# A change to a kernel

A Trainium2 kernel in raw Bass. Each change is traced through the code before it is run; then its result is given, and at the end why.

## The inputs

The reference program's inputs, by name, type and shape:

~~~text
x: float32 [100000, 128]
src: int32 [50000]
dst: int32 [50000]
edge_weight: float32 [50000]
L0_gnn_W: float32 [128, 128]
L0_gnn_b: float32 [128]
L1_gnn_W_self: float32 [128, 128]
L1_gnn_b_self: float32 [128]
L1_gnn_W_nei: float32 [128, 128]
L1_gnn_b_nei: float32 [128]
L2_gnn_W1: float32 [128, 128]
L2_gnn_W2: float32 [128, 128]
L3_gnn_Wg: float32 [256, 128]
L3_gnn_bg: float32 [128]
L3_gnn_Ws: float32 [128, 128]
L3_gnn_bs: float32 [128]
L3_gnn_Wr: float32 [128, 128]
L3_gnn_br: float32 [128]
~~~

## The kernel

This version passes the check below. Parts that the changes do not touch are left out, as marked.

~~~python
from contextlib import ExitStack
import numpy as np
import concourse.bass as bass
from concourse import mybir
F32 = mybir.dt.float32
BF16 = mybir.dt.bfloat16
I32 = mybir.dt.int32
ALU = mybir.AluOpType
ACT = mybir.ActivationFunctionType
AX = mybir.AxisListType
P = 128
NODES = 100000
EDGES = 50000
EPS = 1e-5
WIN = 160
NW = 4
BATCH = WIN * NW
NT = BATCH // P
BATCHES = -(-NODES // BATCH)
PADDED = BATCHES * BATCH
TAIL = NODES - (BATCHES - 1) * BATCH
CAP = 125
EROWS = EDGES // CAP
COLS = 400
HALO = CAP
SPAN = COLS + 2 * HALO
WINDOWS = 640
GROUPS = WINDOWS // P
HI = WINDOWS // 32
SLOTS = 4
ROW = P + 3
INV, NMEAN, NMI = P, P + 1, P + 2
PARAMS = 20
SRC, DST, LOC, DEG, EWT = 0, 4, 8, 12, 16
TILES = EDGES // CAP
TRASH = PADDED
SUM = P + 1
NOWHERE = -4096.0
def settle(eng, moved):
    eng.sem_inc(moved, 1)
class Batch:
    def __init__(self, i, c):
        self.i, self.c = i, c
        self.n = SLOTS * i + c
        self.slot = c % SLOTS
        self.lap = i + c // SLOTS
    def back(self, k):
        return Batch(self.i, self.c - k)
    @property
    def before(self):
        return isinstance(self.n, int) and self.n < 0
    @property
    def real(self):
        return not isinstance(self.n, int) or 0 <= self.n < BATCHES
class Event:
    def __init__(self, sem, layers, moved):
        self.sem, self.layers, self.moved = sem, layers, moved
    def wait(self, eng, layer, b):
        if not b.before:
            base = BATCHES * sum(l < layer for l in self.layers)
            eng.wait_ge(self.sem, base + b.n + 1)
            if eng.engine == mybir.EngineType.SP and not isinstance(b.n, int):
                settle(eng, self.moved)
class Landed:
    def __init__(self, sems, per, moved):
        self.sems, self.per, self.moved = sems, per, moved
    def wait(self, eng, layer, b):
        if not b.before:
            laps = len(range(b.slot, BATCHES, SLOTS))
            base = sum(v for l, v in self.per.items() if l < layer) * laps
            eng.wait_ge(self.sems[b.slot], base + self.per[layer] * (b.lap + 1))
            if eng.engine == mybir.EngineType.SP and not isinstance(b.n, int):
                settle(eng, self.moved)
    def all(self, eng, layer):
        for s in range(SLOTS):
            last = Batch(0, range(s, BATCHES, SLOTS)[-1])
            last.slot, last.lap = s, last.n // SLOTS
            self.wait(eng, layer, last)
def steps(eng, depth, body):
    first = -(-depth // SLOTS) + 1
    last = (BATCHES - 1) // SLOTS
    for i in range(first):
        for u in range(SLOTS):
            body(Batch(i, u))
    with eng.Fori(first, last) as i:
        for u in range(SLOTS):
            body(Batch(i, u))
    for t in range(last * SLOTS, BATCHES + depth):
        body(Batch(t // SLOTS, t % SLOTS))
def build(nc, x, src, dst, edge_weight, W0, b0, W_self, b_self, W_nei, b_nei, W1, W2,
# ... lines 91 to 93 left out
    with ctx:
        def sem(name):
            return ctx.enter_context(nc.semaphore(name))
        def sb(name, shape, dt=F32, of=ctx):
            return of.enter_context(nc.sbuf_tensor(name, shape, dt))
        def dram(name, shape, dt=F32):
            return nc.dram_tensor(name, shape, dt, kind="Internal").ap()
        nodes = [x, dram("x1", [PADDED, ROW]), dram("x2", [PADDED, ROW]), dram("x3", [PADDED, ROW])]
        sums = dram("sums", [PADDED + P, SUM])
        inv_dram = dram("inv_dram", [EDGES])
        low_dram = dram("low_dram", [WINDOWS])
        ident = sb("ident", [P, P])
        iota_win = sb("iota_win", [P, NW, WIN])
        iota_pair = sb("iota_pair", [P, NW, 2 * P])
        params = sb("params", [P, BATCHES + 3, PARAMS], I32)
        flag = sb("flag", [1, 1], I32)
        g_earlier = sb("g_earlier", [CAP, CAP])
        g_trash = sb("g_trash", [CAP, 1])
        g_ones = sb("g_ones", [CAP, CAP])
        g_msg = sb("g_msg", [CAP, SUM])
        g_zero = sb("g_zero", [P, NT * SUM])
        edges = sb("edges", [CAP, COLS, 3], I32)
# ... lines 116 to 128 left out
        biase = sb("biase", [3, 4, P], BF16)
        def pre(name, shape, dt=F32):
            return sb(name, shape, dt, early)
        dst_halo = pre("dst_halo", [CAP, SPAN], I32)
# ... lines 133 to 138 left out
        falls = pre("falls", [CAP, COLS])
        bad = pre("bad", [CAP, 1])
        wid = pre("wid", [CAP, COLS], I32)
        wid_hi = pre("wid_hi", [CAP, COLS], I32)
        wid_lo = pre("wid_lo", [CAP, COLS], I32)
        iota32 = pre("iota32", [CAP, 32])
        is_hi = pre("is_hi", [CAP, COLS, HI], BF16)
        is_lo = pre("is_lo", [CAP, COLS, 32], BF16)
        count = pre("count", [HI, 32])
        upto = pre("upto", [HI, 32])
        low = pre("low", [HI, 32])
        over = pre("over", [HI, 32])
        bad_hi = pre("bad_hi", [HI, 1])
        rows_up = pre("rows_up", [HI, HI])
        ones_col = pre("ones_col", [P, 1])
# ... lines 154 to 164 left out
        table = pre("table", [P, 4, GROUPS, CAP])
# ... lines 166 to 171 left out
        b_hi = pre("b_hi", [3, 6, P], BF16)
        b_mid = pre("b_mid", [3, 6, P], BF16)
        b_lo = pre("b_lo", [3, 6, P], BF16)
        b_r1 = pre("b_r1", [3, 6, P])
        b_r2 = pre("b_r2", [3, 6, P])
        b_mix = pre("b_mix", [3, 2, 6, P])
        src_raw = pre("src_raw", [CAP, COLS], I32)
        ew_raw = pre("ew_raw", [CAP, COLS], I32)
        early.close()
        ep = sb("ep", [P, SLOTS, PARAMS], I32)
        rows = sb("rows", [P, SLOTS, 2 * NW, ROW])
        xn = sb("xn", [P, SLOTS, NT, ROW])
        xo = sb("xo", [P, SLOTS, NT, ROW])
        xh = sb("xh", [P, SLOTS, NT, P])
        sel = sb("sel", [P, SLOTS, NW * 2 * P])
        msg = sb("msg", [P, SLOTS, NW, P])
        scale = sb("scale", [P, SLOTS, NW])
# ... lines 189 to 213 left out
        g_mean = sb("g_mean", [P, NT, P])
        ps_e = ctx.enter_context(nc.psum_tensor("ps_e", [P, 1024], F32))
        ps_t = ctx.enter_context(nc.psum_tensor("ps_t", [P, 1024], F32))
        ps_o = ctx.enter_context(nc.psum_tensor("ps_o", [P, 2, 1024], F32))
        joined = sem("joined")
        moved = sem("moved")
        ALL = (0, 1, 3)
        def ev(name, layers=ALL):
            return Event(sem(name), [l for l in layers if l in ALL], moved)
        def landed(name, per):
            return Landed([sem(f"{name}{s}") for s in range(SLOTS)], {l: v for l, v in per.items() if l in ALL}, moved)
        ep_in = landed("ep_in", {l: 16 for l in ALL})
        gathered = landed("gathered", {0: 64, 1: 64, 2: 64, 3: 128})
# ... lines 227 to 286 left out
        gn_step = sem("gn_step")
        def join(eng, k):
            eng.drain().then_inc(joined, 1)
            eng.wait_ge(joined, 5 * k)
# ... lines 291 to 307 left out
        p_rank = sem("p_rank")
        p_wt = sem("p_wt")
        p_wtc = sem("p_wtc")
        p_tab = sem("p_tab")
        p_tabt = sem("p_tabt")
        p_tabc = sem("p_tabc")
        p_step = sem("p_step")
        dst_rows = dst.rearrange("(p c) -> p c", c=COLS)
        edge_rows = [src.rearrange("(r c) -> r c", c=CAP), dst.rearrange("(r c) -> r c", c=CAP),
                     edge_weight.rearrange("(r c) -> r c", c=CAP), inv_dram.rearrange("(r c) -> r c", c=CAP)]
        def sp_prepare(sp):
            sp.dma_start(dst_halo[:, HALO:HALO + COLS], dst_rows).then_inc(p_dst[0], 16)
            sp.wait_ge(p_halo, 1)
            sp.dma_start(dst_halo[1:CAP, 0:HALO], dst_rows[0:CAP - 1, COLS - HALO:COLS]).then_inc(p_dst[1], 16)
            sp.dma_start(dst_halo[0:CAP - 1, HALO + COLS:SPAN], dst_rows[1:CAP, 0:HALO]).then_inc(p_dst[2], 16)
            sp.dma_start(src_raw[:], src.rearrange("(p c) -> p c", c=COLS)).then_inc(p_raw, 16)
            sp.dma_start(ew_raw[:], edge_weight.bitcast(I32).rearrange("(p c) -> p c", c=COLS)).then_inc(p_raw, 16)
            for k, w in enumerate((W0, W_self, W_nei)):
                sp.dma_start(w_raw[:, k, :], w).then_inc(p_w, 16)
# ... lines 327 to 340 left out
            sp.wait_ge(p_lowd, 16)
            with nc.allow_non_contiguous_dma(reason="640 words once"):
                sp.dma_start(low_w[:], low_dram.rearrange("(g p) -> p g", p=P)).then_inc(p_lowin, 16)
            sp.wait_ge(p_lowin, 16)
            sp.wait_ge(p_invd, 16)
            sp.wait_ge(p_w, 16 * 27)
        def pool_prepare(pool):
            g = nc.gpsimd
            g.memset(ident[:], 0.0).then_inc(p_pool, 1)
            pool.wait_ge(p_pool, 1)
            g.affine_select(out=ident[:], in_=ident[:], compare_op=ALU.not_equal, fill=1.0, base=0,
                            pattern=[[-1, P]], channel_multiplier=1).then_inc(p_pool, 1)
            g.iota(iota_win[:], pattern=[[0, NW], [1, WIN]], base=0, channel_multiplier=0,
                   allow_small_or_imprecise_dtypes=True).then_inc(p_pool, 1)
            g.iota(iota_pair[:], pattern=[[P - WIN, NW], [1, 2 * P]], base=0, channel_multiplier=0,
                   allow_small_or_imprecise_dtypes=True).then_inc(p_pool, 1)
            g.iota(iota32[:], pattern=[[1, 32]], base=0, channel_multiplier=0,
                   allow_small_or_imprecise_dtypes=True).then_inc(p_pool, 1)
            g.iota(iota_slot[:], pattern=[[1, CAP]], base=0, channel_multiplier=0,
                   allow_small_or_imprecise_dtypes=True).then_inc(p_pool, 1)
            g.iota(win_base[:], pattern=[[WIN, WINDOWS]], base=0, channel_multiplier=0,
                   allow_small_or_imprecise_dtypes=True).then_inc(p_pool, 1)
            g.memset(rows_up[:], 1.0).then_inc(p_pool, 1)
            g.iota(g_trash[:], pattern=[[0, 1]], base=TRASH, channel_multiplier=1,
                   allow_small_or_imprecise_dtypes=True).then_inc(p_pool, 1)
            g.memset(g_earlier[:], 1.0).then_inc(p_pool, 1)
            pool.wait_ge(p_pool, 10)
            g.affine_select(out=g_earlier[:], in_=g_earlier[:], compare_op=ALU.is_gt, fill=0.0, base=0,
                            pattern=[[-1, CAP]], channel_multiplier=1).then_inc(p_pool, 1)
            g.affine_select(out=rows_up[:], in_=rows_up[:], compare_op=ALU.is_gt, fill=0.0, base=0,
                            pattern=[[1, HI]], channel_multiplier=-1).then_inc(p_pool, 1)
            pool.wait_ge(p_rows, 1)
            for f in range(3):
                to = fetched_i[:, f] if f < 2 else fetched_f[:, 0]
                for k, at in enumerate((row0, row1)):
                    for q in range(GROUPS):
                        g.indirect_dma_start(to[:, k, q, :], None, edge_rows[f], bass.IndirectOffsetOnAxis(
                            ap=at[:, q:q + 1], axis=0)).then_inc(p_fetch, 16)
            pool.wait_ge(p_invd, 16)
            for k, at in enumerate((row0, row1)):
                for q in range(GROUPS):
                    g.indirect_dma_start(fetched_f[:, 1, k, q, :], None, edge_rows[3], bass.IndirectOffsetOnAxis(
                        ap=at[:, q:q + 1], axis=0)).then_inc(p_fetch, 16)
        def act_prepare(act):
            pass
        def pe_prepare(pe):
            pe.wait_ge(p_pool, 12)
            pe.wait_ge(p_w, 16 * 27)
            for k in range(3):
                mm = pe.transpose(ps_t[:, k * P:(k + 1) * P], w_raw[:, k, :], ident[:])
            mm.then_inc(p_wt, 1)
            pe.wait_ge(p_onehot, 2)
            for c in range(COLS):
                mm = pe.matmul(ps_o[0:HI, 0, 0:32], is_hi[:, c, :], is_lo[:, c, :], start=(c == 0), stop=(c == COLS - 1))
            mm.then_inc(p_count, 1)
            pe.wait_ge(p_upto, 1)
            pe.matmul(ps_o[0:HI, 1, 0:1], rows_up[:], upto[:, 31:32], start=True, stop=True).then_inc(p_rank, 1)
            pe.wait_ge(p_upto, 2)
            pe.matmul(ps_o[0:1, 1, 512:513], bad[:], ones_col[0:CAP, :], start=True, stop=False)
            pe.matmul(ps_o[0:1, 1, 512:513], bad_hi[:], ones_col[0:HI, :], start=False, stop=True).then_inc(p_rank, 1)
            for f in range(4):
                pe.wait_ge(p_tab, f + 1)
                if f:
                    pe.wait_ge(p_tabc, f)
                for q in range(GROUPS):
                    mm = pe.transpose(ps_t[0:CAP, q * P:(q + 1) * P], table[:, f, q, :], ident[:])
                mm.then_inc(p_tabt, 1)
        def dve_prepare(dve):
            v = nc.vector
            n = [0]
            def done(ins):
                n[0] += 1
                ins.then_inc(p_step, 1)
                dve.wait_ge(p_step, n[0])
            v.memset(dst_halo[:, 0:HALO], -1)
            v.memset(dst_halo[:, HALO + COLS:SPAN], 1 << 20).then_inc(p_halo, 1)
            v.memset(eps_col[:], EPS)
            v.memset(ones3[:], 1.0)
            v.memset(ones_col[:], 1.0)
            v.memset(same[:], 0.0)
            v.memset(params[:], 0)
            done(v.memset(ones_row[:], 1.0))
            v.memset(g_ones[:], 1.0)
# ... lines 424 to 445 left out
            v.tensor_tensor(is_hi[:], wid[:].rearrange("p (c a) -> p c a", a=1).to_broadcast([CAP, COLS, HI]),
                            iota32[:, 0:HI].rearrange("p (a h) -> p a h", a=1).to_broadcast([CAP, COLS, HI]),
                            ALU.is_equal).then_inc(p_onehot, 1)
            v.tensor_tensor(is_lo[:], wid_lo[:].rearrange("p (c a) -> p c a", a=1).to_broadcast([CAP, COLS, 32]),
                            iota32[:].rearrange("p (a h) -> p a h", a=1).to_broadcast([CAP, COLS, 32]),
                            ALU.is_equal).then_inc(p_onehot, 1)
            dve.wait_ge(p_w, 16 * 27)
            done(v.tensor_tensor(b_sum[:], b_raw[:, 1, :], b_raw[:, 2, :], ALU.add))
# ... lines 454 to 469 left out
            dve.wait_ge(p_wt, 1)
            v.tensor_copy(w0t[:], ps_t[:, 0:P])
            v.tensor_copy(wselft[:], ps_t[:, P:2 * P])
            done(v.tensor_copy(wneit[:], ps_t[:, 2 * P:3 * P]))
            dve.wait_ge(p_count, 1)
            done(v.tensor_copy(count[:], ps_o[0:HI, 0, 0:32]))
            v.tensor_tensor_scan(upto[:], ones_row[0:HI, 0:32], count[:], 0.0, ALU.mult, ALU.add).then_inc(p_upto, 1)
            done(v.tensor_scalar(over[:], count[:], float(CAP), None, ALU.is_gt))
            done(v.tensor_reduce(bad_hi[:], over[:], AX.X, ALU.max))
            done(v.tensor_tensor(low[:], upto[:], count[:], ALU.subtract))
            dve.wait_ge(p_rank, 1)
            v.tensor_copy(over[:, 0:1], ps_o[0:HI, 1, 0:1]).then_inc(p_upto, 1)
            dve.wait_ge(p_upto, 2)
            v.tensor_scalar(low[:], low[:], over[:, 0:1], None, ALU.add).then_inc(p_low, 1)
            dve.wait_ge(p_rank, 2)
            done(v.tensor_scalar(flag[:], ps_o[0:1, 1, 512:513], 1.0, None, ALU.min))
            dve.wait_ge(p_lowin, 16)
            done(v.tensor_scalar(row0[:], low_w[:], 1.0 / CAP, -(CAP // 2) / CAP, ALU.mult, ALU.add))
            done(v.tensor_scalar(row0f[:], row0[:], float(EROWS - 1), None, ALU.min))
            v.tensor_copy(row0[:], row0f[:])
            v.tensor_scalar(row1[:], row0f[:], 1.0, float(EROWS - 1), ALU.add, ALU.min).then_inc(p_rows, 1)
            done(v.scalar_tensor_tensor(out=start[:], in0=row0f[:], scalar=-float(CAP), in1=low_w[:],
                                        op0=ALU.mult, op1=ALU.add))
# ... lines 493 to 504 left out
            wins = BATCHES * NW
            def column(tab, at):
                return tab[0:CAP, 0:BATCHES, at:at + NW]
            def windows(ap):
                return ap[0:CAP, 0:wins].rearrange("p (n k) -> p n k", k=NW)
            dve.wait_ge(p_tabt, 1)
            v.tensor_copy(column(params, SRC), windows(ps_t)).then_inc(p_tabc, 1)
            dve.wait_ge(p_tabt, 2)
            v.tensor_copy(column(params, DST), windows(ps_t))
# ... lines 514 to 520 left out
            done(v.memset(to[:, :, LOC:LOC + NW], NOWHERE))
            v.tensor_scalar(column(to, LOC), windows(dtab), NOWHERE, None, ALU.add)
            dve.wait_ge(p_tabt, 3)
            v.tensor_copy(column(to, EWT), windows(ps_t)).then_inc(p_tabc, 1)
            dve.wait_ge(p_tabt, 4)
            done(v.tensor_copy(column(to, DEG), windows(ps_t)))
        def node_rows(l, b, r=NT):
            return nodes[l][bass.ds(BATCH * b.n, r * P), :].rearrange("(r p) c -> p r c", p=P)
        def edge_params(b, at, n=NW):
            return ep[:, b.slot, at:at + n].bitcast(F32)
        def sp_layer(sp, l):
            store = {0: 6, 1: 5, 2: 5, 3: 4}[l]
            width = P if l == 0 else ROW
            def body(t):
                b = t
                if b.real:
                    gathered.wait(sp, l, b.back(SLOTS))
                    e_sel.wait(sp, l, b.back(SLOTS))
                    if l in (1, 2):
                        e_scale.wait(sp, l, b.back(SLOTS))
                    sp.dma_start(ep[:, b.slot, :], params[:, bass.ds(b.n, 1), :].rearrange("p a c -> p (a c)")
                                 ).then_inc(ep_in.sems[b.slot], 16)
                    n_out.wait(sp, l, b.back(SLOTS))
                    if l:
                        n_norm.wait(sp, l, b.back(SLOTS))
                    if l == 0 and b.n is not None and isinstance(b.n, int) and b.n == BATCHES - 1:
                        sp.dma_start(xn[:, b.slot, 0, 0:P], x[NODES - TAIL:NODES - TAIL + P, :]
                                     ).then_inc(x_in.sems[b.slot], 16)
                        sp.dma_start(xn[0:TAIL - P, b.slot, 1, 0:P], x[NODES - TAIL + P:NODES, :]
                                     ).then_inc(x_tail, 16)
                    else:
                        sp.dma_start(xn[:, b.slot, :, 0:width], node_rows(l, b)).then_inc(x_in.sems[b.slot], 16)
                b = t.back(store)
                if not b.real:
                    return
                if l < 3:
                    n_fin.wait(sp, l, b)
                    sp.dma_start(node_rows(l + 1, b), xo[:, b.slot]).then_inc(x_stored.sems[b.slot], 16)
                else:
                    n_out.wait(sp, l, b)
                    if isinstance(b.n, int) and b.n == BATCHES - 1:
                        sp.dma_start(out[NODES - TAIL:NODES - TAIL + P, :], xo[:, b.slot, 0, 0:P]
                                     ).then_inc(x_stored.sems[b.slot], 16)
                        sp.dma_start(out[NODES - TAIL + P:NODES, :], xo[0:TAIL - P, b.slot, 1, 0:P]
                                     ).then_inc(out_tail, 16)
                        sp.wait_ge(out_tail, 16)
                    else:
                        sp.dma_start(out[bass.ds(BATCH * b.n, BATCH), :].rearrange("(r p) c -> p r c", p=P),
                                     xo[:, b.slot, :, 0:P]).then_inc(x_stored.sems[b.slot], 16)
            steps(sp, store, body)
            x_stored.all(sp, l)
        def pool_layer(pool, l):
            width = P if l == 0 else ROW
            def body(b):
                ep_in.wait(pool, l, b)
                e_norm.wait(pool, l, b.back(SLOTS))
                if l in (1, 2):
                    e_scale.wait(pool, l, b.back(SLOTS))
                if l == 3:
                    e_normd.wait(pool, l, b.back(SLOTS))
                settle(pool, moved)
                for k in range(2 * NW if l == 3 else NW):
                    nc.gpsimd.indirect_dma_start(
                        rows[:, b.slot, k, 0:width], None, nodes[l],
                        bass.IndirectOffsetOnAxis(ap=ep[:, b.slot, k:k + 1], axis=0)
                    ).then_inc(gathered.sems[b.slot], 16)
# ... lines 587 to 617 left out
        def update(l, b):
            return ps_o[:, 0 if l == 3 else b.c % 2, 0:BATCH].rearrange("p (r f) -> p r f", f=P)
        def finish_rows(dve, l, b):
            s = b.slot
            n_std.wait(dve, l, b)
            nc.vector.reciprocal(xo[:, s, :, INV], std[:, s, :]).then_inc(n_inv.sem, 1)
            n_inv.wait(dve, l, b)
            nc.vector.tensor_tensor(xo[:, s, :, NMI], xo[:, s, :, NMEAN], xo[:, s, :, INV], ALU.mult
                                    ).then_inc(n_fin.sem, 1)
# ... lines 627 to 740 left out
            def new_std(b):
                n_var.wait(act, l, b)
                n_fin.wait(act, l, b.back(SLOTS))
                a.activation(std[:, b.slot, :], var[:, b.slot, :, 1], ACT.Sqrt, bias=eps_col[:]
                             ).then_inc(n_std.sem, 1)
            def normalise_nodes(b):
                s = b.slot
                x_in.wait(act, l, b)
                n_tr.wait(act, l, b.back(SLOTS))
                for r in range(NT):
                    last = a.activation(xh[:, s, r, :], xn[:, s, r, 0:P], ACT.Identity,
                                        bias=xn[:, s, r, NMI:NMI + 1], scale=xn[:, s, r, INV:INV + 1])
                last.then_inc(n_norm.sem, 1)
            def take_aggregate(b):
                s = b.slot
                e_agg.wait(act, l, b)
                n_mm.wait(act, l, b.back(SLOTS))
                a.copy(agg_t[:, s, :].rearrange("p (w j) -> p w j", w=NW),
                       ps_e[:].rearrange("p (w j) -> p w j", w=NW)[:, :, 0:WIN]).then_inc(n_aggt.sem, 1)
            def take_nodes(b):
                s = b.slot
                n_tr.wait(act, l, b)
                n_mm.wait(act, l, b.back(SLOTS))
                a.activation(h_t[:, s, :], ps_t[:, 0:BATCH], ACT.Relu).then_inc(n_ht.sem, 1)
# ... lines 765 to 785 left out
            def body12(t):
                b = t.back(2)
                if b.real:
                    normalise_nodes(b)
                    take_aggregate(b)
                    if l == 1:
                        take_nodes(b)
                b = t.back(4)
                if b.real:
                    new_std(b)
# ... lines 796 to 819 left out
            def aggregate(b):
                s = b.slot
                e_norm.wait(pe, l, b)
                e_sel.wait(pe, l, b)
                n_aggt.wait(pe, l, b.back(1))
                for w in range(NW):
                    mm = pe.matmul(ps_e[:, 2 * P * w:2 * P * w + WIN], msg[:, s, w, :],
                                   sel[:, s, WIN * w:WIN * (w + 1)], start=True, stop=True)
                mm.then_inc(e_agg.sem, 1)
            def turn_nodes(b):
                n_norm.wait(pe, l, b)
                (n_prod if l == 2 else n_ht).wait(pe, l, b.back(1))
                for r in range(NT):
                    mm = pe.transpose(ps_t[:, P * r:P * (r + 1)], xh[:, b.slot, r, :], ident[:])
                mm.then_inc(n_tr.sem, 1)
            def start_with(b, bias):
                o = 0 if l == 3 else b.c % 2
                pe.matmul(ps_o[:, o, 0:4 * P], ones3[:], bias[:].rearrange("p q f -> p (q f)"),
                          start=True, stop=False, skip_group_check=True)
                pe.matmul(ps_o[:, o, 4 * P:BATCH], ones3[:], bias[:, 0, :],
                          start=True, stop=False, skip_group_check=True)
# ... lines 841 to 909 left out
        def fetches(l, k):
            return 16 * TILES * sum(len(fetch[m]) for m in range(l - k, l)), 16 * len(fetch[l])
        class Steps:
            def __init__(self, eng, sem, base, per):
                self.eng, self.sem, self.base, self.per = eng, sem, base, per
            def turn(self, t):
                self.at, self.n = self.base + self.per * t, 0
            def __call__(self, ins):
                self.n += 1
                assert self.n <= self.per
                ins.then_inc(self.sem, 1)
                self.eng.wait_ge(self.sem, self.at + self.n)
        EDGE_STEPS = 13
        NODE_STEPS = 11
        def general_zero(eng, k):
            with eng.Fori(0, BATCHES) as t:
                eng.dma_start(sums[bass.ds(BATCH * t, BATCH), :].rearrange("(r p) c -> p r c", p=P),
                              g_zero[:].rearrange("p (r c) -> p r c", c=SUM)).then_inc(g_zeroed, 16)
            eng.dma_start(sums[TRASH:TRASH + P, :], g_zero[:, 0:SUM]).then_inc(g_zeroed, 16)
            eng.wait_ge(g_zeroed, 16 * (BATCHES + 1) * (k + 1))
        def sp_edges(sp, l, k):
            general_zero(sp, k)
            with sp.Fori(0, TILES) as t:
                sp.dma_start(g_edge[:], edges[:, bass.ds(t, 1), :].rearrange("p a c -> p (a c)")
                             ).then_inc(g_edge_in, 16)
                sp.wait_ge(g_added, 16 * TILES * k + 16 * t + 16)
                settle(sp, moved)
# ... lines 937 to 1033 left out
        def per_batch(eng, body):
            with eng.Fori(0, BATCHES - 1) as t:
                body(t)
            body(BATCHES - 1)
        def sp_nodes(sp, l, k):
            def body(t):
                n = BATCHES * k + t
                last = isinstance(t, int)
                at = Batch(0, 0)
                at.n = t
                if l == 0 and last:
                    sp.dma_start(xn[:, 0, 0, 0:P], x[NODES - TAIL:NODES - TAIL + P, :]).then_inc(gn_in, 16)
                    sp.wait_ge(gn_in, 16 * n + 16)
                    sp.dma_start(xn[0:TAIL - P, 0, 1, 0:P], x[NODES - TAIL + P:NODES, :]).then_inc(x_tail, 16)
                else:
                    sp.dma_start(xn[:, 0, :, 0:P], node_rows(l, at)[:, :, 0:P]).then_inc(gn_in, 16)
                sp.dma_start(g_sums[:], sums[bass.ds(BATCH * t, BATCH), :].rearrange("(r p) c -> p r c", p=P)
                             ).then_inc(gn_sums_in, 16)
                sp.wait_ge(gn_out, n + 1)
                settle(sp, moved)
                if l < 3:
                    sp.dma_start(node_rows(l + 1, at), xo[:, 0]).then_inc(gn_stored, 16)
                elif last:
                    sp.dma_start(out[NODES - TAIL:NODES - TAIL + P, :], xo[:, 0, 0, 0:P]).then_inc(gn_stored, 16)
                    sp.dma_start(out[NODES - TAIL + P:NODES, :], xo[0:TAIL - P, 0, 1, 0:P]).then_inc(out_tail, 16)
                    sp.wait_ge(out_tail, 16)
                else:
                    sp.dma_start(out[bass.ds(BATCH * t, BATCH), :].rearrange("(r p) c -> p r c", p=P),
                                 xo[:, 0, :, 0:P]).then_inc(gn_stored, 16)
                sp.wait_ge(gn_stored, 16 * n + 16)
                settle(sp, moved)
# ... lines 1065 to 1069 left out
            def body(t):
                then.turn(t)
                n = BATCHES * k + t + 1
                dve.wait_ge(gn_in, 16 * n)
                if l == 0 and isinstance(t, int):
                    dve.wait_ge(x_tail, 16)
                for again, x_rows in enumerate((xn, xo)):
                    for r in range(NT):
                        last = v.bn_stats(stat[:, 0, r, :], x_rows[:, 0, r, 0:P])
                    then(last)
                    settle(dve, moved)
                    for r in range(NT):
                        last = v.bn_aggr(var[:, 0, r, :], stat[:, 0, r, :])
                    last.then_inc(gn_var, 1)
                    dve.wait_ge(gn_std, 2 * n - 1 + again)
                    then(v.reciprocal(x_rows[:, 0, :, INV], std[:, 0, :]))
                    then(v.tensor_scalar(x_rows[:, 0, :, NMEAN], var[:, 0, :, 0], -1.0, None, ALU.mult))
                    last = v.tensor_tensor(x_rows[:, 0, :, NMI], x_rows[:, 0, :, NMEAN], x_rows[:, 0, :, INV], ALU.mult)
                    if again:
                        last.then_inc(gn_out, 1)
                        break
                    then(last)
                    for r in range(NT):
                        last = v.tensor_scalar(xh[:, 0, r, :], xn[:, 0, r, 0:P], xn[:, 0, r, INV:INV + 1],
                                               xn[:, 0, r, NMI:NMI + 1], ALU.mult, ALU.add)
                    dve.wait_ge(gn_sums_in, 16 * n)
                    if l == 1:
                        then(v.tensor_scalar(g_deg[:], g_sums[:, :, P], 1.0, None, ALU.max))
                        then(v.reciprocal(g_deg[:], g_deg[:]))
                        for r in range(NT):
                            last = v.tensor_scalar(g_mean[:, r, :], g_sums[:, r, 0:P], g_deg[:, r:r + 1], None, ALU.mult)
                    else:
                        last = v.tensor_copy(g_mean[:], g_sums[:, :, 0:P])
                    last.then_inc(gn_ready, 1)
                    if l == 2:
                        dve.wait_ge(gn_take, n)
                        v.tensor_tensor(prod_t[:, 0, :], agg_t[:, 0, :], h_t[:, 0, :], ALU.mult).then_inc(gn_prod, 1)
                    dve.wait_ge(gn_mm, n)
                    add_to = xn[:, 0, :, 0:P]
                    if l == 3:
                        then(v.tensor_tensor(g_mean[:], g_mean[:], xn[:, 0, :, 0:P], ALU.add))
                        add_to = g_mean[:]
                    new = ps_o[:, 0, 0:BATCH].rearrange("p (r f) -> p r f", f=P)
                    if l == 1:
                        then(v.scalar_tensor_tensor(out=xo[:, 0, :, 0:P], in0=new, scalar=0.0, in1=add_to,
                                                    op0=ALU.max, op1=ALU.add))
                    else:
                        then(v.tensor_tensor(xo[:, 0, :, 0:P], new, add_to, ALU.add))
                while then.n < NODE_STEPS:
                    then(v.memset(g_deg[0:1, 0:1], 0.0))
            per_batch(dve, body)
        def act_nodes(act, l, k):
            a = nc.scalar
            def body(t):
                n = BATCHES * k + t + 1
                act.wait_ge(gn_var, 2 * n - 1)
                a.activation(std[:, 0, :], var[:, 0, :, 1], ACT.Sqrt, bias=eps_col[:]).then_inc(gn_std, 1)
                act.wait_ge(gn_tr, n)
                a.copy(agg_t[:, 0, :], ps_e[:, 0:BATCH])
                a.activation(h_t[:, 0, :], ps_t[:, 0:BATCH], ACT.Relu).then_inc(gn_take, 1)
                act.wait_ge(gn_var, 2 * n)
                a.activation(std[:, 0, :], var[:, 0, :, 1], ACT.Sqrt, bias=eps_col[:]).then_inc(gn_std, 1)
            per_batch(act, body)
        def pe_nodes(pe, l, k):
            def body(t):
                n = BATCHES * k + t + 1
                pe.wait_ge(gn_ready, n)
                for r in range(NT):
                    pe.transpose(ps_e[:, P * r:P * (r + 1)], g_mean[:, r, :], ident[:])
                for r in range(NT):
                    mm = pe.transpose(ps_t[:, P * r:P * (r + 1)], xh[:, 0, r, :], ident[:])
                mm.then_inc(gn_tr, 1)
                pe.wait_ge(gn_take, n)
                bias = (bias0, bias1, None, bias3)[l]
                if l == 2:
                    pe.wait_ge(gn_prod, t + 1)
                else:
                    pe.matmul(ps_o[:, 0, 0:4 * P], ones3[:], bias[:].rearrange("p q f -> p (q f)"),
                              start=True, stop=False, skip_group_check=True)
                    pe.matmul(ps_o[:, 0, 4 * P:BATCH], ones3[:], bias[:, 0, :],
                              start=True, stop=False, skip_group_check=True)
                terms = {0: [(agg_t, w0t)], 1: [(h_t, wselft), (agg_t, wneit)], 2: [(agg_t, w1), (prod_t, w2)],
                         3: [(h_t, wr)]}[l]
                for r in range(NT):
                    for j, (left, w) in enumerate(terms):
                        mm = pe.matmul(ps_o[:, 0, P * r:P * (r + 1)], left[:, 0, P * r:P * (r + 1)], w[:],
                                       start=(l == 2 and j == 0), stop=(j == len(terms) - 1), skip_group_check=True)
                mm.then_inc(gn_mm, 1)
            per_batch(pe, body)
        block = ctx.enter_context(nc.Block())
        def program(eng, prepare, layer, edges_pass, nodes_pass):
# ... lines 1161 to 1164 left out
                for l in range(4):
                    edges_pass(eng, l, l)
                    join(eng, 2 + 2 * l)
                    nodes_pass(eng, l, l)
                    join(eng, 3 + 2 * l)
            with eng.Else():
                k = 1
                for l in range(4):
                    if l == 2:
                        edges_pass(eng, l, 0)
                        k += 1
                        join(eng, k)
                        nodes_pass(eng, l, 0)
                    else:
                        layer(eng, l)
                    k += 1
                    join(eng, k)
        def nothing(eng, l, k):
            pass
        @block.sync
        def _(sp):
            program(sp, sp_prepare, sp_layer, sp_edges, sp_nodes)
        @block.gpsimd
        def _(pool):
            program(pool, pool_prepare, pool_layer, pool_edges, nothing)
        @block.scalar
        def _(act):
            program(act, act_prepare, act_layer, act_edges, act_nodes)
        @block.tensor
        def _(pe):
            program(pe, pe_prepare, pe_layer, pe_edges, pe_nodes)
        @block.vector
        def _(dve):
            program(dve, dve_prepare, dve_layer, dve_edges, dve_nodes)
_INS = ["x", "src", "dst", "edge_weight", "L0_gnn_W", "L0_gnn_b", "L1_gnn_W_self", "L1_gnn_b_self",
        "L1_gnn_W_nei", "L1_gnn_b_nei", "L2_gnn_W1", "L2_gnn_W2", "L3_gnn_Wg", "L3_gnn_bg", "L3_gnn_Ws",
        "L3_gnn_bs", "L3_gnn_Wr", "L3_gnn_br"]
def kernel(**inputs):
# ... lines 1203 to 1206 left out
    for name in _INS:
        a = np.ascontiguousarray(inputs[name])
        arrays[f"in_{name}"] = a
        args.append(nc.dram_tensor(f"in_{name}", a.shape, mybir.dt.from_np(a.dtype), kind="ExternalInput").ap())
    args.append(nc.dram_tensor("out_x", (NODES, P), F32, kind="ExternalOutput").ap())
# ... lines 1212 to 1215 left out
~~~

## The check

Each version is built for the chip and then run in the instruction-level simulator with its race detector on. The run must end, and the outputs must be finite and agree with the reference within bounds. A version can fail by a data race, a semaphore race, a deadlock, NaN or inf, wrong values, a read of memory that it has not written, or a refusal by the build. The simulator fills memory that was never written with NaN and refuses most reads of bytes that still belong to an earlier tile.

## Change 1, to the kernel above

~~~diff
--- before.py
+++ after.py
@@ -4,6 +4,7 @@
 from concourse import mybir
 F32 = mybir.dt.float32
 BF16 = mybir.dt.bfloat16
+F16 = mybir.dt.float16
 I32 = mybir.dt.int32
 ALU = mybir.AluOpType
 ACT = mybir.ActivationFunctionType
@@ -27,6 +28,9 @@
 WINDOWS = 640
 GROUPS = WINDOWS // P
 HI = WINDOWS // 32
+WUSED = BATCHES * NW
+GROUP = 4
+LAST_RANK = P
 SLOTS = 4
 ROW = P + 3
 INV, NMEAN, NMI = P, P + 1, P + 2
@@ -35,6 +39,7 @@
 TILES = EDGES // CAP
 TRASH = PADDED
 SUM = P + 1
+REC = 4
 NOWHERE = -4096.0
 def settle(eng, moved):
     eng.sem_inc(moved, 1)
@@ -102,10 +107,12 @@
         sums = dram("sums", [PADDED + P, SUM])
         inv_dram = dram("inv_dram", [EDGES])
         low_dram = dram("low_dram", [WINDOWS])
+        by_src = dram("by_src", [LAST_RANK * WINDOWS + EDGES, REC], I32)
         ident = sb("ident", [P, P])
         iota_win = sb("iota_win", [P, NW, WIN])
         iota_pair = sb("iota_pair", [P, NW, 2 * P])
         params = sb("params", [P, BATCHES + 3, PARAMS], I32)
+        params_src = sb("params_src", [P, BATCHES + 3, PARAMS], I32)
         flag = sb("flag", [1, 1], I32)
         g_earlier = sb("g_earlier", [CAP, CAP])
         g_trash = sb("g_trash", [CAP, 1])
@@ -142,8 +149,6 @@
         wid_hi = pre("wid_hi", [CAP, COLS], I32)
         wid_lo = pre("wid_lo", [CAP, COLS], I32)
         iota32 = pre("iota32", [CAP, 32])
-        is_hi = pre("is_hi", [CAP, COLS, HI], BF16)
-        is_lo = pre("is_lo", [CAP, COLS, 32], BF16)
         count = pre("count", [HI, 32])
         upto = pre("upto", [HI, 32])
         low = pre("low", [HI, 32])
@@ -175,8 +180,32 @@
         b_r1 = pre("b_r1", [3, 6, P])
         b_r2 = pre("b_r2", [3, 6, P])
         b_mix = pre("b_mix", [3, 2, 6, P])
+        iota_w = pre("iota_w", [CAP, WINDOWS], F16)
+        r_earlier = pre("r_earlier", [CAP, CAP], F16)
+        r_later = pre("r_later", [CAP, CAP], F16)
+        r_all = pre("r_all", [CAP, CAP], F16)
+        swid = pre("swid", [CAP, COLS], I32)
+        swid_i = pre("swid_i", [CAP, COLS], I32)
+        swidf = pre("swidf", [CAP, COLS])
+        r_scrap = pre("r_scrap", [CAP, 2, WUSED], F16)
+        rank = pre("rank", [CAP, GROUP])
+        rank_max = pre("rank_max", [CAP, GROUP])
+        rank_row = pre("rank_row", [CAP, GROUP])
+        rank_win = pre("rank_win", [CAP, GROUP])
+        aside = pre("aside", [CAP, GROUP])
+        spare = pre("spare", [CAP, COLS])
+        spill = pre("spill", [CAP, 1])
+        place = pre("place", [CAP, 2, GROUP], I32)
+        rec = pre("rec", [CAP, 2, GROUP, REC], I32)
         src_raw = pre("src_raw", [CAP, COLS], I32)
         ew_raw = pre("ew_raw", [CAP, COLS], I32)
+        counting = ExitStack()
+        is_hi = sb("is_hi", [CAP, COLS, HI], BF16, counting)
+        is_lo = sb("is_lo", [CAP, COLS, 32], BF16, counting)
+        counting.close()
+        records = pre("records", [CAP, COLS, REC], I32)
+        is_win = pre("is_win", [CAP, 4, WUSED], F16)
+        src_table = pre("src_table", [P, WINDOWS, REC], I32)
         early.close()
         ep = sb("ep", [P, SLOTS, PARAMS], I32)
         rows = sb("rows", [P, SLOTS, 2 * NW, ROW])
@@ -217,7 +246,7 @@
         ps_o = ctx.enter_context(nc.psum_tensor("ps_o", [P, 2, 1024], F32))
         joined = sem("joined")
         moved = sem("moved")
-        ALL = (0, 1, 3)
+        ALL = (0, 1, 2, 3)
         def ev(name, layers=ALL):
             return Event(sem(name), [l for l in layers if l in ALL], moved)
         def landed(name, per):
@@ -312,6 +341,122 @@
         p_tabt = sem("p_tabt")
         p_tabc = sem("p_tabc")
         p_step = sem("p_step")
+        r_const = sem("r_const")
+        r_empty = sem("r_empty")
+        r_blank = sem("r_blank")
+        r_records = sem("r_records")
+        r_win = sem("r_win")
+        r_mm = sem("r_mm")
+        r_rank = sem("r_rank")
+        r_step = sem("r_step")
+        r_place = sem("r_place")
+        r_rec_in = [sem("r_rec_in0"), sem("r_rec_in1")]
+        r_out = [sem("r_out0"), sem("r_out1")]
+        r_table_in = sem("r_table_in")
+        r_spill = sem("r_spill")
+        r_spilled = sem("r_spilled")
+        GROUPS_OF_TILES = TILES // GROUP
+        def sp_rank(sp):
+            sp.wait_ge(r_empty, 1)
+            sp.dma_start(by_src[0:LAST_RANK * WINDOWS, :].rearrange("(p c) d -> p (c d)", p=P),
+                         src_table[:].rearrange("p c d -> p (c d)")).then_inc(r_blank, 16)
+            sp.wait_ge(r_records, 1)
+            for i in range(1):
+                for u in range(2):
+                    sp.dma_start(rec[:, u].rearrange("p k d -> p (k d)"),
+                                 records[:, GROUP * u:GROUP * (u + 1), :].rearrange("p k d -> p (k d)")
+                                 ).then_inc(r_rec_in[u], 16)
+            with sp.Fori(1, GROUPS_OF_TILES // 2) as i:
+                for u in range(2):
+                    sp.wait_ge(r_out[u], 16 * GROUP * i)
+                    settle(sp, moved)
+                    sp.dma_start(rec[:, u].rearrange("p k d -> p (k d)"),
+                                 records[:, bass.ds(2 * GROUP * i + GROUP * u, GROUP), :].rearrange("p k d -> p (k d)")
+                                 ).then_inc(r_rec_in[u], 16)
+            for u in range(2):
+                sp.wait_ge(r_out[u], 16 * GROUP * (GROUPS_OF_TILES // 2))
+            sp.dma_start(src_table[:].rearrange("p c d -> p (c d)"),
+                         by_src[0:LAST_RANK * WINDOWS, :].rearrange("(p c) d -> p (c d)", p=P)).then_inc(r_table_in, 16)
+            sp.wait_ge(r_table_in, 16)
+        def pool_rank(pool):
+            def body(i, u):
+                pool.wait_ge(r_place, 2 * i + u + 1)
+                pool.wait_ge(r_rec_in[u], 16 * i + 16)
+                settle(pool, moved)
+                for k in range(GROUP):
+                    nc.gpsimd.indirect_dma_start(
+                        by_src, bass.IndirectOffsetOnAxis(ap=place[:, u, k:k + 1], axis=0), rec[:, u, k, :], None
+                    ).then_inc(r_out[u], 16)
+            pool.wait_ge(r_blank, 16)
+            with pool.Fori(0, GROUPS_OF_TILES // 2) as i:
+                for u in range(2):
+                    body(i, u)
+        def pe_rank(pe):
+            def add(u, mat, q, start, stop):
+                for a, b in ((0, 512), (512, WUSED)):
+                    mm = pe.matmul(ps_o[0:CAP, u, a:b], mat[:], is_win[:, q, a:b], start=start, stop=stop,
+                                   skip_group_check=True)
+                return mm
+            def body(t, c, first):
+                pe.wait_ge(r_win, t + 1)
+                if c > 1 or not first:
+                    pe.wait_ge(r_rank, t - 1)
+                    add(c % 2, r_later, (c - 2) % 4, False, False)
+                if c > 0 or not first:
+                    add(c % 2, r_all, (c - 1) % 4, first and c == 1, False)
+                add(c % 2, r_earlier, c % 4, first and c == 0, True).then_inc(r_mm, 1)
+            pe.wait_ge(r_const, 7)
+            for c in range(4):
+                body(c, c, True)
+            with pe.Fori(1, TILES // 4) as i:
+                for c in range(4):
+                    body(4 * i + c, c, False)
+        def dve_rank(dve):
+            v = nc.vector
+            def windows_of(t, c, first):
+                if not first:
+                    dve.wait_ge(r_mm, t - 1)
+                v.tensor_scalar(is_win[:, c % 4, :], iota_w[:, 0:WUSED],
+                                swidf[:, t:t + 1] if isinstance(t, int) else swidf[:, bass.ds(t, 1)], None,
+                                ALU.is_equal).then_inc(r_win, 1)
+            def take_rank(t, c):
+                if not isinstance(t, int) or t > 1:
+                    dve.wait_ge(r_rank, t - 1)
+                dve.wait_ge(r_mm, t + 1)
+                v.tensor_tensor_reduce(out=r_scrap[:, c % 2, :], in0=ps_o[0:CAP, c % 2, 0:WUSED], in1=is_win[:, c % 4, :],
+                                       scale=1.0, scalar=0.0, op0=ALU.mult, op1=ALU.add,
+                                       accum_out=rank[:, c % 4:c % 4 + 1]).then_inc(r_rank, 1)
+            def take_places(g, u, i):
+                dve.wait_ge(r_rank, GROUP * g + GROUP)
+                v.tensor_tensor(rank_max[:], rank_max[:], rank[:], ALU.max).then_inc(r_step, 1)
+                v.tensor_scalar(rank_row[:], rank[:], float(LAST_RANK), float(WINDOWS), ALU.min, ALU.mult
+                                ).then_inc(r_step, 1)
+                own = slice(GROUP * g, GROUP * (g + 1)) if isinstance(g, int) else bass.ds(GROUP * g, GROUP)
+                v.scalar_tensor_tensor(out=aside[:], in0=rank[:], scalar=float(LAST_RANK), in1=spare[:, own],
+                                       op0=ALU.is_ge, op1=ALU.mult).then_inc(r_step, 1)
+                if not isinstance(i, int) or i > 0:
+                    dve.wait_ge(r_out[u], 16 * GROUP * i)
+                dve.wait_ge(r_step, 4 * g + 3)
+                v.tensor_tensor(rank_win[:], rank_row[:], swidf[:, own], ALU.add).then_inc(r_step, 1)
+                dve.wait_ge(r_step, 4 * g + 4)
+                v.tensor_tensor(place[:, u, :], rank_win[:], aside[:], ALU.add).then_inc(r_place, 1)
+                dve.wait_ge(r_place, g + 1)
+            for t in range(8):
+                windows_of(t, t, t < 4)
+                if t:
+                    take_rank(t - 1, t - 1)
+                if t == 4:
+                    take_places(0, 0, 0)
+            with dve.Fori(1, TILES // 8) as i:
+                for c in range(8):
+                    windows_of(8 * i + c, c, False)
+                    take_rank(8 * i + c - 1, (c - 1) % 8)
+                    if c == 0:
+                        take_places(2 * i - 1, 1, i - 1)
+                    if c == 4:
+                        take_places(2 * i, 0, i)
+            take_rank(TILES - 1, TILES - 1)
+            take_places(GROUPS_OF_TILES - 1, 1, GROUPS_OF_TILES // 2 - 1)
         dst_rows = dst.rearrange("(p c) -> p c", c=COLS)
         edge_rows = [src.rearrange("(r c) -> r c", c=CAP), dst.rearrange("(r c) -> r c", c=CAP),
                      edge_weight.rearrange("(r c) -> r c", c=CAP), inv_dram.rearrange("(r c) -> r c", c=CAP)]
@@ -344,8 +489,21 @@
             sp.wait_ge(p_lowin, 16)
             sp.wait_ge(p_invd, 16)
             sp.wait_ge(p_w, 16 * 27)
+            sp_rank(sp)
         def pool_prepare(pool):
             g = nc.gpsimd
+            g.iota(iota_w[:], pattern=[[1, WINDOWS]], base=0, channel_multiplier=0,
+                   allow_small_or_imprecise_dtypes=True).then_inc(r_const, 1)
+            g.memset(r_earlier[:], 1.0).then_inc(r_const, 1)
+            g.memset(r_later[:], 1.0).then_inc(r_const, 1)
+            g.memset(r_all[:], 1.0).then_inc(r_const, 1)
+            g.iota(spare[:], pattern=[[1, COLS]], base=0, channel_multiplier=COLS,
+                   allow_small_or_imprecise_dtypes=True).then_inc(r_const, 1)
+            pool.wait_ge(r_const, 5)
+            g.affine_select(out=r_earlier[:], in_=r_earlier[:], compare_op=ALU.is_gt, fill=0.0, base=0,
+                            pattern=[[1, CAP]], channel_multiplier=-1).then_inc(r_const, 1)
+            g.affine_select(out=r_later[:], in_=r_later[:], compare_op=ALU.is_ge, fill=0.0, base=0,
+                            pattern=[[-1, CAP]], channel_multiplier=1).then_inc(r_const, 1)
             g.memset(ident[:], 0.0).then_inc(p_pool, 1)
             pool.wait_ge(p_pool, 1)
             g.affine_select(out=ident[:], in_=ident[:], compare_op=ALU.not_equal, fill=1.0, base=0,
@@ -381,6 +539,7 @@
                 for q in range(GROUPS):
                     g.indirect_dma_start(fetched_f[:, 1, k, q, :], None, edge_rows[3], bass.IndirectOffsetOnAxis(
                         ap=at[:, q:q + 1], axis=0)).then_inc(p_fetch, 16)
+            pool_rank(pool)
         def act_prepare(act):
             pass
         def pe_prepare(pe):
@@ -396,8 +555,8 @@
             pe.wait_ge(p_upto, 1)
             pe.matmul(ps_o[0:HI, 1, 0:1], rows_up[:], upto[:, 31:32], start=True, stop=True).then_inc(p_rank, 1)
             pe.wait_ge(p_upto, 2)
-            pe.matmul(ps_o[0:1, 1, 512:513], bad[:], ones_col[0:CAP, :], start=True, stop=False)
-            pe.matmul(ps_o[0:1, 1, 512:513], bad_hi[:], ones_col[0:HI, :], start=False, stop=True).then_inc(p_rank, 1)
+            pe.matmul(ps_e[0:1, 0:1], bad[:], ones_col[0:CAP, :], start=True, stop=False)
+            pe.matmul(ps_e[0:1, 0:1], bad_hi[:], ones_col[0:HI, :], start=False, stop=False)
             for f in range(4):
                 pe.wait_ge(p_tab, f + 1)
                 if f:
@@ -405,6 +564,9 @@
                 for q in range(GROUPS):
                     mm = pe.transpose(ps_t[0:CAP, q * P:(q + 1) * P], table[:, f, q, :], ident[:])
                 mm.then_inc(p_tabt, 1)
+            pe_rank(pe)
+            pe.wait_ge(r_spill, 1)
+            pe.matmul(ps_e[0:1, 0:1], spill[:], ones_col[0:CAP, :], start=False, stop=True).then_inc(r_spilled, 1)
         def dve_prepare(dve):
             v = nc.vector
             n = [0]
@@ -414,6 +576,7 @@
                 dve.wait_ge(p_step, n[0])
             v.memset(dst_halo[:, 0:HALO], -1)
             v.memset(dst_halo[:, HALO + COLS:SPAN], 1 << 20).then_inc(p_halo, 1)
+            v.memset(params_src[:], 0)
             v.memset(eps_col[:], EPS)
             v.memset(ones3[:], 1.0)
             v.memset(ones_col[:], 1.0)
@@ -473,6 +636,9 @@
             done(v.tensor_copy(wneit[:], ps_t[:, 2 * P:3 * P]))
             dve.wait_ge(p_count, 1)
             done(v.tensor_copy(count[:], ps_o[0:HI, 0, 0:32]))
+            done(v.memset(src_table[:], 0))
+            done(v.memset(src_table[:].bitcast(F32)[:, :, 1], NOWHERE))
+            dve.sem_inc(r_empty, 1)
             v.tensor_tensor_scan(upto[:], ones_row[0:HI, 0:32], count[:], 0.0, ALU.mult, ALU.add).then_inc(p_upto, 1)
             done(v.tensor_scalar(over[:], count[:], float(CAP), None, ALU.is_gt))
             done(v.tensor_reduce(bad_hi[:], over[:], AX.X, ALU.max))
@@ -481,8 +647,6 @@
             v.tensor_copy(over[:, 0:1], ps_o[0:HI, 1, 0:1]).then_inc(p_upto, 1)
             dve.wait_ge(p_upto, 2)
             v.tensor_scalar(low[:], low[:], over[:, 0:1], None, ALU.add).then_inc(p_low, 1)
-            dve.wait_ge(p_rank, 2)
-            done(v.tensor_scalar(flag[:], ps_o[0:1, 1, 512:513], 1.0, None, ALU.min))
             dve.wait_ge(p_lowin, 16)
             done(v.tensor_scalar(row0[:], low_w[:], 1.0 / CAP, -(CAP // 2) / CAP, ALU.mult, ALU.add))
             done(v.tensor_scalar(row0f[:], row0[:], float(EROWS - 1), None, ALU.min))
@@ -524,6 +688,28 @@
             v.tensor_copy(column(to, EWT), windows(ps_t)).then_inc(p_tabc, 1)
             dve.wait_ge(p_tabt, 4)
             done(v.tensor_copy(column(to, DEG), windows(ps_t)))
+            v.memset(rank_max[:], 0.0)
+            v.memset(records[:], 0)
+            done(v.tensor_scalar(swid[:], src_raw[:], 5, None, ALU.arith_shift_right))
+            done(v.tensor_scalar(swid_i[:], swid[:], 0.2, -0.4, ALU.mult, ALU.add))
+            done(v.tensor_copy(swidf[:], swid_i[:]))
+            v.scalar_tensor_tensor(out=records[:].bitcast(F32)[:, :, 1], in0=swidf[:], scalar=-float(WIN),
+                                   in1=src_raw[:], op0=ALU.mult, op1=ALU.add)
+            dve.wait_ge(r_const, 7)
+            v.tensor_tensor(spare[:], spare[:], swidf[:], ALU.subtract)
+            v.tensor_copy(records[:, :, 0], dst_halo[:, HALO:HALO + COLS])
+            done(v.tensor_copy(records[:, :, 2], ew_raw[:]))
+            dve.sem_inc(r_records, 1)
+            dve_rank(dve)
+            done(v.tensor_reduce(spill[:], rank_max[:], AX.X, ALU.max))
+            v.tensor_scalar(spill[:], spill[:], float(LAST_RANK), None, ALU.is_ge).then_inc(r_spill, 1)
+            dve.wait_ge(r_spilled, 1)
+            done(v.tensor_scalar(flag[:], ps_e[0:1, 0:1], 1.0, None, ALU.min))
+            dve.wait_ge(r_table_in, 16)
+            by_window = src_table[:, 0:WUSED, :].rearrange("p (n k) d -> p n k d", k=NW)
+            for f, at in enumerate((SRC, LOC, EWT)):
+                last = v.tensor_copy(params_src[:, 0:BATCHES, at:at + NW], by_window[:, :, :, f])
+            done(last)
         def node_rows(l, b, r=NT):
             return nodes[l][bass.ds(BATCH * b.n, r * P), :].rearrange("(r p) c -> p r c", p=P)
         def edge_params(b, at, n=NW):
@@ -538,7 +724,8 @@
                     e_sel.wait(sp, l, b.back(SLOTS))
                     if l in (1, 2):
                         e_scale.wait(sp, l, b.back(SLOTS))
-                    sp.dma_start(ep[:, b.slot, :], params[:, bass.ds(b.n, 1), :].rearrange("p a c -> p (a c)")
+                    table = params_src if l == 2 else params
+                    sp.dma_start(ep[:, b.slot, :], table[:, bass.ds(b.n, 1), :].rearrange("p a c -> p (a c)")
                                  ).then_inc(ep_in.sems[b.slot], 16)
                     n_out.wait(sp, l, b.back(SLOTS))
                     if l:
@@ -1168,17 +1355,9 @@
                     nodes_pass(eng, l, l)
                     join(eng, 3 + 2 * l)
             with eng.Else():
-                k = 1
                 for l in range(4):
-                    if l == 2:
-                        edges_pass(eng, l, 0)
-                        k += 1
-                        join(eng, k)
-                        nodes_pass(eng, l, 0)
-                    else:
-                        layer(eng, l)
-                    k += 1
-                    join(eng, k)
+                    layer(eng, l)
+                    join(eng, 2 + l)
         def nothing(eng, l, k):
             pass
         @block.sync
~~~

### Trace

1. Hunks, in diff order.
- Constants: `F16`, `WUSED` = 157*4 = 628, `GROUP` = 4, `LAST_RANK` = 128, `REC` = 4.
- DRAM `by_src` [131920, 4]; persistent `params_src`.
- `is_hi`/`is_lo` move into a nested stack `counting`, closed before `records`, `is_win`, `src_table`; new early buffers are added.
- `ALL` gains layer 2. There are new `r_*` semaphores and `sp_rank`, `pool_rank`, `pe_rank`, `dve_rank`.
- Pool makes constants on `r_const`. The bad-count matmul moves from `ps_o` to `ps_e` and stays open until `spill`; the second `p_rank` increment and its wait go.
- DVE blanks `src_table`, builds `records`, ranks, sets `flag` late and fills `params_src`.
- `sp_layer` picks the table for l == 2; the Else branch runs `layer` four times with `join(eng, 2 + l)`.

2. Overlapped SBUF. Per partition `is_hi` is 400*20*2 = 16000 B and `is_lo` 25600 B, 41600 together. `records` 6400, `is_win` 5024 and `src_table` 10240 make 21664, so all lie over the one-hots. Can a write land while PE still reads them? The first writer is `done(v.memset(src_table[:], 0))`, after `dve.wait_ge(p_count, 1)`, and `p_count` rises on the last counting matmul. `records` and `is_win` are written later on DVE. Closed.

3. Constants. Five Pool instructions raise `r_const` to 5, `pool.wait_ge(r_const, 5)` follows, and two selects reach 7. `r_earlier` keeps m - p > 0 and `r_later` keeps p - m >= 0; their sum is all ones. Pool instructions are no barrier between cores, by the Trainium skill's GPSIMD page; the wait supplies the order. PE and DVE wait for 7. F16 holds 0..639 exactly.

4. PSUM accumulation by hand. t=0: earlier(0) into half 0, start on both pieces 0:512 and 512:628, which are separate banks. t=1: all(0) with start into half 1, then earlier(1) without. t=2: later(0), all(1), earlier(2) into half 0, none with start; its old content was earlier(0), giving all(0)+all(1)+earlier(2). t=3: later(1), all(2), earlier(3) on all(0)+earlier(1). t=4, i=1, c=0: later of slot 2, all of slot 3, earlier of slot 0, in half 0. Does `stop=True` break the continuation? The Trainium skill's PSUM page says `last_mm` has no observable effect and bits stay set until the next `first_mm`. No start comes later. The sums are exclusive prefix counts.

5. Bank conflict between DVE and PE. `take_rank(t)` reads half t%2 after `r_mm` >= t+1. PE next writes that half at t+2 after `pe.wait_ge(r_rank, t - 1)`, which for t+2 is t+1, so the read is finished. At t=0 and 1 there is no such wait; earlier readers are the `count` copy and the `over[:, 0:1]` copy. The first carries `done`; the second increments `p_upto`, on which DVE waits for 2. PE waits on `r_win`, raised by later DVE work. Closed.

6. `is_win` reuse. Slot t%4 is read by PE at t, t+1 and t+2, and by DVE in `take_rank(t)`. `windows_of(t+4)` waits `r_mm` >= t+3, so the t+2 matmuls ended. For the DVE reader, `take_rank(t+2)` precedes it and waited `r_rank` >= t+1. Middle t=200: wait 199, covering mm(198). Last t=399: wait 398, covering mm(397). First t=4: wait 3. `r_scrap` is covered by the same `r_rank` wait.

7. Could the pair deadlock? `windows_of(t)` needs mm(t-2), which needs `r_win` t-1 and `r_rank` t-3; both are already issued on DVE. `take_rank(t-1)` needs mm(t-1), hence `r_win` t and `r_rank` t-2, also earlier. DVE loops cover 0..7 and 8..399, then `take_rank(399)`; PE covers 0..3 and 4..399. Counts agree at 400.

8. `take_places`. g=0 at t=4, g=1 at i=1 c=0, g=2 at c=4, last g=99. `r_step` gains 4 per group: 4g+3 before `rank_win`, 4g+4 before `place`. The next `take_rank` overwrites `rank[:, 0]` only after `r_step` >= 4g+4, which covers all three readers. `place[:, u]` is rewritten after `r_out[u]` >= 64i: 0 on each half's first use, 64 for g=2, 3136 for g=98 and g=99. Closed.

9. Pool and SP. Pool group 2i+u waits `r_place` 2i+u+1 and `r_rec_in[u]` 16i+16. SP reloads `rec[:, u]` after `r_out[u]` >= 64i, so two loads never share one count. The last slice is 392+4 to 400. Before the loop Pool waits `r_blank`, ordering blanks before scatters. SP reads back after both `r_out` reach 3200.

10. Do scatters in flight touch equal rows? Below rank 128 the row is 640*rank + window, unique by the prefix count. At 128 or above it is 81920 + window + edge - window, from 81920 to 131919, inside 131920. The DMA page demands unique indices within one DMA; these are unique across all of them. How a detector treats data-dependent rows is unstated; on the addresses there is no overlap.

11. Arithmetic. `swid` is src>>5; 0.2*swid - 0.4 is q plus -0.4 to +0.4, rounding to q = src//160. `src_raw` and `ew_raw` need their DMA wait, which lies in omitted lines. Does copying weight bits as I32 damage them? The VectorE page says integers are exact only below 2^24. Even through fp32 the rounding step is 64 near 1.06e9, a change of at most 32 ulp, roughly 4e-6 relative. LOC floats and -4096 have zero low bits. Harmless.

12. `ps_e` group. `bad` starts it, `bad_hi` adds, `spill` adds with stop. Printed PE work between writes only `ps_t` and `ps_o`, other banks, so the bits survive. `bad_hi` was finished before `p_upto` reached 2. `flag` waits `r_spilled` and is closed by `done`. No printed line still waits for `p_rank` 2.

13. Table layout. Read-back puts row p*640+w in `src_table[p, w]`, so the partition is the rank. `by_window` is [128,157,4] per field, matching `params_src[:, 0:157, at:at+4]`. Empty places hold index 0, LOC -4096 and weight 0. DST and DEG stay 0 from the memset; the printed gather uses only columns 0..3 for l=2. The edge formulas of layer 2 are left out.

14. Layers. Event bases count the event's own layers below l, so for an event over all four layers layer 3 starts at 471. All engines pass `join` 2 to 5 in the Else branch, following the first join. `turn_nodes` uses `n_prod` for l=2, now counted. The If branch is unchanged. The full space total cannot be formed; `params_src` adds 12800 B.

15. Weighing. No printed line yields a fault. The riskiest new access is PE's restart on a `ps_o` half that DVE reads, closed by `pe.wait_ge(r_rank, t - 1)`; next is the overlay, closed by `dve.wait_ge(p_count, 1)`. Remaining doubt lies in the omitted layer-2 bodies and space. The forecast is a pass.

Verdict before the run: it passes the check (chance of passing: 71 in 100).

### Result

The version passed the check.

## Why change 1 passed

A near version failed with a data race:

~~~text
RaceCondition: Single-core race (core 0)
WRITE(r_scrap) without proper synchronization with prior op WRITE(r_scrap) which is DVE instruction #116, but this WRITE is only synchronized with DVE instructions through #115.
Prior Instruction I-6587 : DVE TENSOR_TENSOR_REDUCE wait:S[r_mm]>=1 out=[dt.float16@r_scrap_set:[[628, 125], [1, 628]], dt.float32@rank_set:[[4, 125], [1, 1]]] in=[dt.float32@ps_o_set:[[2048, 125], [1, 628]], dt.float16@is_win_set:[[2512, 125], [1, 628]], 0, 1] isa_opcode=174 verify=True op_name=TENSOR_TENSOR_REDUCE rd1_en=True subdim=0 shape=CustomDveShape.TTSS imm2=0.0 row=1 perf_max=0 stateful=False 
[cut]
~~~

From that version to this one (the hunks that bear on the fault; 9 others are left out):

~~~diff
--- before.py
+++ after.py
@@ -188,8 +188,11 @@
         swid_i = pre("swid_i", [CAP, COLS], I32)
         swidf = pre("swidf", [CAP, COLS])
-        r_scrap = pre("r_scrap", [CAP, WUSED], F16)
+        r_scrap = pre("r_scrap", [CAP, 2, WUSED], F16)
         rank = pre("rank", [CAP, GROUP])
         rank_max = pre("rank_max", [CAP, GROUP])
         rank_row = pre("rank_row", [CAP, GROUP])
+        rank_win = pre("rank_win", [CAP, GROUP])
+        aside = pre("aside", [CAP, GROUP])
+        spare = pre("spare", [CAP, COLS])
         spill = pre("spill", [CAP, 1])
         place = pre("place", [CAP, 2, GROUP], I32)
@@ -418,6 +421,8 @@
                                 ALU.is_equal).then_inc(r_win, 1)
             def take_rank(t, c):
+                if not isinstance(t, int) or t > 1:
+                    dve.wait_ge(r_rank, t - 1)
                 dve.wait_ge(r_mm, t + 1)
-                v.tensor_tensor_reduce(out=r_scrap[:], in0=ps_o[0:CAP, c % 2, 0:WUSED], in1=is_win[:, c % 4, :],
+                v.tensor_tensor_reduce(out=r_scrap[:, c % 2, :], in0=ps_o[0:CAP, c % 2, 0:WUSED], in1=is_win[:, c % 4, :],
                                        scale=1.0, scalar=0.0, op0=ALU.mult, op1=ALU.add,
                                        accum_out=rank[:, c % 4:c % 4 + 1]).then_inc(r_rank, 1)
~~~

The easiest place to break is the discarded product `r_scrap`, which every `take_rank` writes on DVE. The near version had one buffer and only `dve.wait_ge(r_mm, t + 1)`. Its message names as prior write the reduce with `wait:S[r_mm]>=1`, which is `take_rank(0)`. The second is cut, and likely is `take_rank(1)`. There `r_mm` >= 2 implies only `r_win` >= 2, so DVE is covered through the window write just before that reduce. This fits "only synchronized with DVE instructions through #115", with the prior write at #116.

The passing version writes `r_scrap[:, c % 2, :]`, so calls 0 and 1 use different halves. Call t returns to a half last written by call t-2, and `dve.wait_ge(r_rank, t - 1)` proves that call complete. For t > 1 PE's `pe.wait_ge(r_rank, t - 1)` before `r_mm` reaches t+1 implies the same. The halves are therefore the decisive edit; either edit alone was not run.

The deciding rule comes from the message: two DVE writes to the same bytes need a completed wait or an explicit drain between them, program order not sufficing. `r_scrap` is never read in the printed code, so harm on a chip looks unlikely (not run). The other shared resources keep their own waits: `ps_o` halves by `r_rank`, `is_win` slots by `r_mm`.

The trace in hindsight. The forecast was right. Step 6 decided it: "`r_scrap` is covered by the same `r_rank` wait", true because call t+2 waits for `r_rank` >= t+1. It was one clause, and step 15 ranked PE's return to `ps_o` above it. Recounted: 400 turns, `r_out` 64, 3136 and 3200, last row 131919, 21664 B of overlay. Step 11 left the DMA wait for `src_raw` and `ew_raw` to omitted lines, step 13 the layer-2 edge formulas, step 14 the first join and the space total. The pass settles all of these for the simulator and build, as well as step 10's doubt about data-dependent rows.

To carry over. When a reduction's unused full-size output goes to a scratch buffer in a pipelined DVE loop, treat it as a real write: find the wait proving the last write to those same bytes complete, and with two halves check that it reaches turn t-2.
